# A change to a kernel

A Trainium2 kernel in raw Bass. Each change is traced through the code before it is run; then its result is given, and at the end why.

## The inputs

From the reference program:

~~~python
kernel_name = 'mk_sandwich_d2_jaxref_r4_b7c72c'
~~~

The reference program's inputs, by name, type and shape:

~~~text
L0_attn_x: float32 [8, 512, 512]
L0_ffn_factors: float32 [8, 512, 512]
L0_ffn_bias: float32 [512]
L1_attn_norm_scale: float32 [512]
L1_attn_split_scale: float32 [512]
L1_attn_Wq: float32 [512, 512]
L1_attn_Wk: float32 [128, 512]
L1_attn_Wv: float32 [128, 512]
L1_attn_Wo: float32 [512, 512]
L1_ffn_gate_w: float32 [1408, 512]
L1_ffn_up_w: float32 [1408, 512]
L1_ffn_down_w: float32 [512, 1408]
L1_ffn_gate_s: float32 [1408]
L1_ffn_up_s: float32 [1408]
L1_ffn_down_s: float32 [512]
~~~

## The kernel

This version passes the check below. Parts that the changes do not touch are left out, as marked.

~~~python
from contextlib import ExitStack
import concourse.bass as bass
from concourse import mybir
P = 128
B = 8
N = 512
T = N // P
HEADS = 8
GROUPS = 2
DH = 64
HPG = HEADS // GROUPS
INTER = 1408
# ... lines 13 to 26 left out
def rows_of(dram, b):
    if isinstance(b, int):
        return dram[b, :, :].rearrange("(t p) n -> p t n", p=P)
    return dram[bass.ds(b, 1), :, :].rearrange("a (t p) n -> p (a t) n", p=P)
# ... lines 31 to 34 left out
        last = nc.tensor.matmul(out, lhsT, rhs, start=(n == 0), stop=(n == len(pairs) - 1))
# ... lines 36 to 56 left out
def row_scales(nc, s, pool, mv, ve, rs, shift, exponent, step, at):
    nc.gpsimd.tensor_scalar(ve, mv[:, :, 1], EPS, None, ALU.add)
    nc.gpsimd.tensor_scalar(shift, mv[:, :, 0], -1.0, None, ALU.mult).then_inc(step, 1)
    pool.wait_ge(step, at + 1)
    nc.gpsimd.tensor_tensor(rs, ve, exponent, ALU.pow).then_inc(step, 1)
    pool.wait_ge(step, at + 2)
    return nc.gpsimd.tensor_tensor(shift, shift, rs, ALU.mult)
class FirstNorm:
    def __init__(self, nc, s, stack, name):
        def sb(what, shape):
            return stack.enter_context(nc.sbuf_tensor(f"{name}_{what}", shape, F32, side="right"))
        def sem(what):
            return s.stack.enter_context(nc.semaphore(f"{name}_{what}"))
        self.bn, self.mv = sb("bn", [P, T, 6]), sb("mv", [P, T, 2])
        self.ve, self.rs, self.shift = sb("ve", [P, T]), sb("rs", [P, T]), sb("shift", [P, T])
        self.own_bn, self.stats = sem("own_bn"), sem("stats")
        self.pool_step, self.scales = sem("pool_step"), sem("scales")
    def statistics(self, nc, dve, tiles):
        for t in range(T):
            last = nc.vector.bn_stats(self.bn[:, t, :], tiles[t])
        last.then_inc(self.own_bn, 1)
        dve.wait_ge(self.own_bn, 1)
        for t in range(T):
            last = nc.vector.bn_aggr(self.mv[:, t, :], self.bn[:, t, :])
        last.then_inc(self.stats, 1)
    def row_scales(self, nc, s, pool):
        pool.wait_ge(self.stats, 1)
        row_scales(nc, s, pool, self.mv, self.ve[:, :], self.rs[:, :], self.shift[:, :],
                   s.minus_half[:, :], self.pool_step, 0).then_inc(self.scales, 1)
def column_attention(nc, s, x_in, factors, following):
    with ExitStack() as ctx:
        def sb(name, shape, dt=F32):
            return ctx.enter_context(nc.sbuf_tensor(name, shape, dt))
        def sem(name):
            return s.stack.enter_context(nc.semaphore("a0_" + name))
# ... lines 92 to 101 left out
        bn = sb("bn", [P, T, 6])
        mv = sb("mv", [P, T, 2])
# ... lines 104 to 117 left out
        x_loaded = [sem("x_loaded0"), sem("x_loaded1")]
        factor_loaded, factor_used = sem("factor_loaded"), sem("factor_used")
        own_bn, stats = sem("own_bn"), sem("stats")
        pool_step, scales = sem("pool_step"), sem("scales")
# ... lines 122 to 127 left out
        ctx_normed, added = sem("ctx_normed"), sem("added")
# ... lines 129 to 131 left out
        def _(sp):
            def load_x(b, p):
                dst = s.x[:, b * T:(b + 1) * T, :] if isinstance(b, int) else s.x[:, bass.ds(b * T, T), :]
                sp.dma_start(dst, rows_of(x_in, b)).then_inc(x_loaded[p], 16)
            load_x(0, 0)
            def load(b, p, first, last):
                if not last:
                    sp.wait_ge(x_loaded[p], (b - p) * 8 + 16)
                    load_x(b + 1, 1 - p)
                if first:
                    sp.dma_start(s.factor_sum[:, :, :], rows_of(factors, b)).then_inc(factor_loaded, 16)
                else:
                    sp.wait_ge(factor_loaded, b * 16)
                    sp.wait_ge(factor_used, b)
                    sp.dma_start(factor[:, :, :], rows_of(factors, b)).then_inc(factor_loaded, 16)
            over_batches(sp, load)
        @block.gpsimd
        def _(pool):
            pool.sem_inc(added, 2)
            def scales_of(b):
                wait_alone(pool, s, stats, b + 1)
                row_scales(nc, s, pool, mv, ve[:, :], rs[:, :], shift[:, :], s.minus_half[:, :],
                           pool_step, b * 2).then_inc(scales, 1)
# ... lines 155 to 162 left out
            def output_scales(b):
                wait_alone(pool, s, ostats, b + 1)
                row_scales(nc, s, pool, omv, ove[:, :], ors[:, :], oshift[:, :], s.minus_half[:, :],
                           opool, b * 2).then_inc(oscales, 1)
            def add(b, t):
                pool.wait_ge(ctx_normed, b * T + t + 1 + T)
                x = tile_of(s.x, b * T + t)
                nc.gpsimd.tensor_tensor(x, x, normed[:, t % 2, :], ALU.add).then_inc(added, 1)
# ... lines 171 to 179 left out
                        scales_of(b + 1)
                    if before == 2:
                        add(b - 2, t)
                if not last:
                    for t in range(T):
                        lo_of(b + 1, 1 - p, t)
            over_batches_two_behind(pool, body)
# ... lines 187 to 194 stand in the diff
            def exp(b, p, t):
                act.wait_ge(max_ready, b * T + t + 1)
                if not (isinstance(b, int) and b == 0):
                    act.wait_ge(turn_ready, b * 8 - 4 + t + 1 )
                nc.scalar.activation(prob[:, t, :], score[t % 2][:, :], ACT.Exp,
                                     bias=neg_max[:, p * T + t:p * T + t + 1], scale=1.0,
                                     accum_out=row_sum[:, p * T + t:p * T + t + 1]).then_inc(exp_ready, 1)
# ... lines 202 to 207 left out
            def norm(b, t):
# ... lines 209 to 212 left out
                else:
                    act.wait_ge(added, b * T + t + 1)
                nc.scalar.activation(normed[:, t % 2, :], context[t][:, :], ACT.Identity,
                                     bias=oshift[:, t:t + 1], scale=ors[:, t:t + 1]).then_inc(ctx_normed, 1)
# ... lines 217 to 229 left out
        def _(dve):
            def stats_of(b, p):
                n = b // 2 if isinstance(b, int) else None
                dve.wait_ge(x_loaded[p], (b - p) * 8 + 16)
                for t in range(T):
                    last = nc.vector.bn_stats(bn[:, t, :], tile_of(s.x, b * T + t))
                last.then_inc(own_bn, 1)
                wait_alone(dve, s, own_bn, b + 1)
                for t in range(T):
                    last = nc.vector.bn_aggr(mv[:, t, :], bn[:, t, :])
                last.then_inc(stats, 1)
            def normalised(b, p, tiles):
                if tiles[0] == 0:
                    dve.wait_ge(scales, b + 1)
                for t in tiles:
                    nc.vector.tensor_scalar(xn[:, p, t, :], tile_of(s.x, b * T + t), mv[:, t, 0:1],
# ... lines 246 to 264 left out
            def output_stats(b, t):
                dve.wait_ge(ctx_ready, (b + 1) * T + t + 1)
                last = nc.vector.bn_stats(obn[:, t, :], context[t][:, :])
                if t == T - 1:
                    last.then_inc(own_obn, 1)
                    wait_alone(dve, s, own_obn, b + 1)
                    for t in range(T):
                        last = nc.vector.bn_aggr(omv[:, t, :], obn[:, t, :])
                    last.then_inc(ostats, 1)
            stats_of(0, 0)
            normalised(0, 0, range(T))
            hi_of_xn(0, 0)
            def body(b, p, first, last):
                for t in range(T):
                    maximum(b, p, t)
                    lo_of(b, p, t)
                    if t == 0 and not last:
                        stats_of(b + 1, 1 - p)
# ... lines 283 to 289 left out
                                                ALU.add).then_inc(factor_used, 1)
                    if t >= 2 and not last:
                        normalised(b + 1, 1 - p, (0, 1) if t == 2 else (2, 3))
                    inverse(b, p, t)
                if not last:
                    hi_of_xn(b + 1, 1 - p)
                for t in range(T):
                    if not first:
# ... lines 298 to 307 stand in the diff
                nc.vector.tensor_tensor(x, x, normed[:, t % 2, :], ALU.add).then_inc(last_added, 1)
        @block.tensor
        def _(pe):
            def scores(b, p, t, first):
                if t == 0:
                    pe.wait_ge(xh_ready, (b + 1) * T)
                    pe.wait_ge(xl_ready, (b + 1) * T)
                if not (first and t < 2):
# ... lines 316 to 320 left out
            def turn(b, p, g, first):
# ... lines 322 to 327 left out
                for k in range(T):
                    at = slice(k * P, (k + 1) * P)
                    src = xn[:, p, g, at] if g < T else prob[:, g - T, at]
                    last = nc.tensor.transpose(turned[g % 2][:, at], src, s.identity[:, :])
# ... lines 332 to 342 left out
                for t in range(T):
                    scores(b, p, t, first)
                    turn(b, p, t, first)
                for t in range(T):
                    if not first:
                        contexts(b - 1, 1 - p, t)
                    turn(b, p, T + t, first)
# ... lines 350 to 356 stand in the diff
        def sem(name):
            return s.stack.enter_context(nc.semaphore("f0_" + name))
        mh = sb("mh", [P, T, N], F32R)
        ml = sb("ml", [P, T, N], F32R)
        bias_rows = sb("bias_rows", [P, N])
        xn = sb("xn2", [P, 2, T, N])
        xth = sb("xth2", [P, 2, T, N], F32R)
# ... lines 364 to 366 left out
        bn, mv, ve, rs, shift = norm_in.bn, norm_in.mv, norm_in.ve, norm_in.rs, norm_in.shift
# ... lines 368 to 372 left out
        turned = [ctx.enter_context(nc.psum_tensor(f"turned2_{i}", [P, N], F32)) for i in range(2)]
        mix = [ctx.enter_context(nc.psum_tensor(f"mix{i}", [P, N], F32)) for i in range(T)]
        bias_loaded, weights = sem("bias_loaded"), sem("weights")
        own_bn, stats, pool_step, scales = norm_in.own_bn, norm_in.stats, norm_in.pool_step, norm_in.scales
        xn_ready, turn_ready, hi_ready, lo_ready = (
            sem("xn_ready"), sem("turn_ready"), sem("hi_ready"), sem("lo_ready"))
        mix_ready, mixed_ready, own_obn, ostats, opool, oscales = (
# ... lines 380 to 387 stand in the diff
            sp.dma_start(bias_rows[:, :], bias.partition_broadcast(P)).then_inc(bias_loaded, 16)
            fetch(sp, "start")
            def store(b, p, first, last):
                if last:
                    sp.wait_ge(first_stored, 16)
                    fetch(sp, "stored")
                    sp.wait_ge(last_added, T)
# ... lines 395 to 402 stand in the diff
            def scales_of(b):
                if not (isinstance(b, int) and b == 0):
                    pool.wait_ge(xn_ready, b * T)
                wait_alone(pool, s, stats, b + 1)
                row_scales(nc, s, pool, mv, ve[:, :], rs[:, :], shift[:, :], s.minus_half[:, :],
                           pool_step, b * 2).then_inc(scales, 1)
            def output_scales(b):
                wait_alone(pool, s, ostats, b + 1)
                row_scales(nc, s, pool, omv, ove[:, :], ors[:, :], oshift[:, :], s.minus_half[:, :],
                           opool, b * 2).then_inc(oscales, 1)
            def add(b, t):
                pool.wait_ge(normed_ready, b * T + t + 1 + T)
                x = tile_of(s.x, b * T + t)
                nc.gpsimd.tensor_tensor(x, x, normed[:, t % 2, :], ALU.add).then_inc(added, 1)
# ... lines 417 to 432 left out
        def _(act):
            act.sem_inc(normed_ready, T)
            def normalised(b, p):
                act.wait_ge(scales, b + 1)
                if not (isinstance(b, int) and b < 2):
                    act.wait_ge(turn_ready, (b - 1) * T)
                for t in range(T):
                    nc.scalar.activation(xn[:, p, t, :], tile_of(s.x, b * T + t), ACT.Identity,
                                         bias=shift[:, t:t + 1], scale=rs[:, t:t + 1]).then_inc(xn_ready, 1)
# ... lines 442 to 447 left out
            def norm(b, t):
# ... lines 449 to 452 left out
                else:
                    act.wait_ge(added, b * T + t + 1)
                nc.scalar.activation(normed[:, t % 2, :], mixed[:, t, :], ACT.Identity,
                                     bias=oshift[:, t:t + 1], scale=ors[:, t:t + 1]).then_inc(normed_ready, 1)
# ... lines 457 to 471 left out
        def _(dve):
            def tile_stats(b, t):
                if t == 0 and not (isinstance(b, int) and b == 0):
                    dve.wait_ge(stats, b)
                tile = nc.vector.bn_stats(bn[:, t, :], tile_of(s.x, b * T + t))
                if t == T - 1:
                    tile.then_inc(own_bn, 1)
            def stats_of(b):
                if not (isinstance(b, int) and b == 0):
                    dve.wait_ge(scales, b)
                wait_alone(dve, s, own_bn, b + 1)
                for t in range(T):
                    last = nc.vector.bn_aggr(mv[:, t, :], bn[:, t, :])
                last.then_inc(stats, 1)
# ... lines 486 to 502 left out
            def output_stats(b):
                wait_alone(dve, s, own_obn, b + 1)
                for t in range(T):
                    last = nc.vector.bn_aggr(omv[:, t, :], obn[:, t, :])
                last.then_inc(ostats, 1)
            dve.sem_inc(mixed_ready, T)
            def body(b, p, first, last):
                for t in range(T):
                    lo_of(b, p, t)
                    if t < 2 and not last:
                        tile_stats(b + 1, 2 * t)
                        tile_stats(b + 1, 2 * t + 1)
                        if t == 1:
                            stats_of(b + 1)
                    if not first:
                        mixed_of(b - 1, t)
                        tile_output_stats(b - 1, t)
                if first:
                    dve.wait_ge(weights, 1)
                    nc.vector.tensor_tensor(ml[:, :, :], s.factor_sum[:, :, :], mh[:, :, :].bitcast(F32),
                                            ALU.subtract).then_inc(weights, 1)
# ... lines 524 to 529 stand in the diff
            output_stats(B - 1)
            for t in range(T):
                dve.wait_ge(normed_ready, B * T + t + 1)
                x = tile_of(s.x, (B - 1) * T + t)
                nc.vector.tensor_tensor(x, x, normed[:, t % 2, :], ALU.add).then_inc(last_added, 1)
        @block.tensor
        def _(pe):
            def turn(b, p, t, first):
# ... lines 538 to 562 left out
def prepare(nc, s):
    s.identity = s.stack.enter_context(nc.sbuf_tensor("identity", [P, P], F32))
    s.minus_half = s.stack.enter_context(nc.sbuf_tensor("minus_half", [P, T], F32))
    s.minus_one = s.stack.enter_context(nc.sbuf_tensor("minus_one", [P, T], F32))
    s.eps_rms = s.stack.enter_context(nc.sbuf_tensor("eps_rms", [P, T], F32))
    s.plus_half = s.stack.enter_context(nc.sbuf_tensor("plus_half", [P, T], F32))
    s.waits_passed = s.stack.enter_context(nc.semaphore("waits_passed"))
    zeroed = s.stack.enter_context(nc.semaphore("identity_zeroed"))
# ... lines 571 to 618 left out
SHARES, END = side_schedule()
AHEAD = sum(name[0] in "hkv" or name == "q0" for name in NAMES)
WO = [END[f"wo{t}"] for t in range(T)]
RESIDUAL = [at - 1 for at in WO]
NORM = [WO[-1] + 4 + t for t in range(T)]
# ... lines 624 to 643 left out
    return not drain and (not last or name in ("q1", "q2", "q3"))
def attention_fetch(nc, s, stack, norm_scale, split_scale, wq_t, wk_t, wv_t, wo_t, x_in):
    def sb(name, shape):
        return stack.enter_context(nc.sbuf_tensor("g_" + name, shape, F32, side="right"))
# ... lines 648 to 651 left out
    s.w_loaded = s.stack.enter_context(nc.semaphore("a1_w_loaded"))
    s.x_first_loaded = s.stack.enter_context(nc.semaphore("a1_x_first_loaded"))
    def fetch(sp, when):
        if when == "start":
            for dst, src in ((s.prob[:, :, :], wq_t), (s.total[:, :, :], wo_t),
                             (blocks_of(s.out_sum[:, 0, :]), wk_t), (blocks_of(s.out_sum[:, 1, :]), wv_t)):
                sp.dma_start(dst, src.rearrange("(k p) n -> p k n", p=P)).then_inc(s.w_loaded, 16)
            for dst, src in ((s.feature[:, 0, :], norm_scale), (s.feature[:, 1, :], split_scale)):
                sp.dma_start(dst, src).then_inc(s.w_loaded, 16)
# ... lines 661 to 667 stand in the diff
        def sem(name):
            return s.stack.enter_context(nc.semaphore("a1_" + name))
        def bank(name):
            return ctx.enter_context(nc.psum_tensor("g_" + name, [P, N], F32))
        KV = GROUPS * DH
        wqh, wql = sb("wqh", [P, T, N], F32R), sb("wql", [P, T, N], F32R)
        wkh, wkl = sb("wkh", [P, T, KV], F32R), sb("wkl", [P, T, KV], F32R)
# ... lines 675 to 677 left out
        hth, htl = sb("hth", [P, T, N], F32R), sb("htl", [P, T, N], F32R)
        res = sb("res", [P, T, N])
        h = sb("h", [P, 2, N])
        q = sb("q", [P, HEADS, N], F32R)
        kh, kl = sb("kh", [P, 2, GROUPS, N], F32R), sb("kl", [P, 2, GROUPS, N], F32R)
        v = sb("v", [P, 2, T, GROUPS, 2 * DH], F32R)
        pth, ptl = sb("pth", [P, 2, T, N], F32R), sb("ptl", [P, 2, T, N], F32R)
# ... lines 685 to 691 stand in the diff
        rms, inv_rms = sb("rms", [P, T]), sb("inv_rms", [P, T])
        hs, hshift = sb("hs", [P, T]), sb("hshift", [P, T])
        obn, omv = sb("obn", [P, T, 6]), sb("omv", [P, T, 2])
        ove, ors, oshift = sb("ove", [P, T]), sb("ors", [P, T]), sb("oshift", [P, T])
        neg_max, row_sum, inv_sum = sb("neg_max", [P, 4]), sb("row_sum", [P, 4]), sb("inv_sum", [P, 4])
        score = [bank("score0"), bank("score1")]
        turned = [bank("turned0"), bank("turned1")]
        output = [bank("output0"), bank("output1")]
        side = [bank("side0"), bank("side1")]
        scaled, w_hi, w_lo = sem("scaled"), sem("w_hi"), sem("w_lo")
        scaled_step = sem("scaled_step")
# ... lines 703 to 709 stand in the diff
        inv_ready, prob_ready = sem("inv_ready"), sem("prob_ready")
        turn_ready, hi_ready, lo_ready = sem("turn_ready"), sem("hi_ready"), sem("lo_ready")
        out_ready, part_ready, sum_ready = sem("out_ready"), sem("part_ready"), sem("sum_ready")
        oh_ready, ol_ready, k_repeated = sem("oh_ready"), sem("ol_ready"), sem("k_repeated")
        xn_ready, total_ready = sem("xn_ready"), sem("total_ready")
        ostats, opool, oscales = sem("ostats"), sem("opool"), sem("oscales")
        normed_ready, added = sem("normed_ready"), sem("added")
# ... lines 717 to 721 left out
        def _(sp):
            def store(b):
                if isinstance(b, int) and b == B - 1:
                    sp.wait_ge(last_added, T)
                else:
                    sp.wait_ge(added, (b + 2) * T)
                sp.dma_start(rows_of(x_out, b), res[:, :, :]).then_inc(stored, 16)
            def body(b, p, first, last):
                if not last:
                    if not first:
                        sp.wait_ge(h_ready, b * T)
                        sp.wait_ge(x_loaded[1 - p], (b + 1 - (1 - p)) * 8)
                    sp.dma_start(x[:, 1 - p, :, :], rows_of(x_in, b + 1)).then_inc(x_loaded[1 - p], 16)
                if not first:
                    sp.wait_ge(stored, b * 16)
                    sp.dma_start(res[:, :, :], rows_of(x_in, b - 1)).then_inc(res_loaded, 16)
                    if last:
                        sp.wait_ge(h_ready, B * T)
# ... lines 740 to 746 stand in the diff
            store(B - 1)
        @block.gpsimd
        def _(pool):
            pool.sem_inc(added, T)
            pool.sem_inc(ol_ready, T)
            def scales_of(b, p, part):
                at = b * 6
                if part == 0:
# ... lines 755 to 759 left out
                    wait_alone(pool, s, stats, b + 1)
                    nc.gpsimd.tensor_scalar(var[:, 0, :], mv[:, :, 1], EPS, None, ALU.add)
                    nc.gpsimd.tensor_copy(var[:, 1, :], mv[:, :, 1])
                    nc.gpsimd.tensor_scalar(shift[:, :], mv[:, :, 0], -1.0, None, ALU.mult).then_inc(pool_step, 1)
                    pool.wait_ge(pool_step, at + 1)
                    nc.gpsimd.tensor_tensor(power[:, :, :], var[:, :, :], exponents[:, :, :],
                                            ALU.pow).then_inc(pool_step, 1)
                    pool.wait_ge(pool_step, at + 2)
                    nc.gpsimd.tensor_tensor(shift[:, :], shift[:, :], power[:, 0, :], ALU.mult)
                elif part == 1:
                    nc.gpsimd.tensor_tensor(rms[:, :], power[:, 1, :], power[:, 0, :], ALU.mult).then_inc(pool_step, 1)
                    pool.wait_ge(pool_step, at + 3)
                    nc.gpsimd.tensor_tensor(rms[:, :], rms[:, :], s.eps_rms[:, :], ALU.add).then_inc(pool_step, 1)
                    pool.wait_ge(pool_step, at + 4)
                    nc.gpsimd.tensor_tensor(inv_rms[:, :], rms[:, :], s.minus_one[:, :],
                                            ALU.pow).then_inc(pool_step, 1)
                    pool.wait_ge(pool_step, at + 5)
                    nc.gpsimd.tensor_tensor(hs[:, :], power[:, 0, :], inv_rms[:, :], ALU.mult).then_inc(pool_step, 1)
                    nc.gpsimd.tensor_tensor(hshift[:, :], shift[:, :], inv_rms[:, :],
                                            ALU.mult).then_inc(scales, 1)
            def keep_scales(b, p):
                if not isinstance(b, int) or b > 1:
                    pool.wait_ge(xn_ready, (b - 1) * T)
                wait_alone(pool, s, scales, b + 1)
# ... lines 784 to 801 left out
            def output_scales(b):
                wait_alone(pool, s, ostats, b + 1)
                row_scales(nc, s, pool, omv, ove[:, :], ors[:, :], oshift[:, :], s.minus_half[:, :],
                           opool, b * 2).then_inc(oscales, 1)
            def add(b, t):
                pool.wait_ge(normed_ready, b * T + t + 1)
                nc.gpsimd.tensor_tensor(res[:, t, :], res[:, t, :], total[:, t, :],
                                        ALU.add).then_inc(added, 1)
# ... lines 810 to 817 left out
            def step(b, p, u, first, last, drain):
# ... lines 819 to 828 left out
                if u == WO[-1] + 2 and not first:
# ... lines 830 to 832 left out
                if not last and not drain:
                    if u in SCALES:
                        scales_of(b + 1, 1 - p, SCALES.index(u))
                    if u == WO[-1] + 1:
                        keep_scales(b + 1, 1 - p)
            def body(b, p, first, last):
                for u in range(UNITS):
# ... lines 840 to 847 stand in the diff
                if t == 0:
                    act.wait_ge(scales, b + 1)
                nc.scalar.activation(h[:, t % 2, :], x[:, p, t, :], ACT.Identity, bias=hshift[:, t:t + 1],
                                     scale=hs[:, t:t + 1]).then_inc(h_ready, 1)
            def hi_of(b, p, name):
                act.wait_ge(side_ready, side_use(b, name) + 1)
                src = side[side_at(name)]
                if name[0] == "h":
                    t = int(name[1])
                    last = nc.scalar.copy(hth[:, :, t * P:(t + 1) * P], blocks_of(src[:, :]))
                elif name[0] == "q":
                    m = int(name[1])
                    for e, half in enumerate(HALF):
                        last = nc.scalar.copy(q[half, 2 * m + e, :], src[half, :])
                elif name == "k":
                    for g in range(GROUPS):
                        for half in HALF:
                            last = nc.scalar.copy(kh[half, 1 - p, g, :], src[HALF[g], :])
                else:
                    last = nc.scalar.copy(v[:, 1 - p, :, :, 0:DH],
                                          src[:, :].rearrange("p (t g d) -> p t g d", t=T, g=GROUPS))
# ... lines 869 to 874 left out
            def exp(g, u, first):
# ... lines 876 to 879 left out
                nc.scalar.activation(prob[:, at, :], score[u % 2][:, :], ACT.Exp, bias=neg_max[:, at:at + 1],
# ... lines 881 to 883 left out
                nc.scalar.copy(v_lo_part[:, hd % 2, :], output[hd % 2][HALF[1], :]).then_inc(part_ready, 1)
            def norm(b, t):
                if t == 0:
                    act.wait_ge(oscales, b + 1)
                nc.scalar.activation(total[:, t, :], total[:, t, :], ACT.Identity,
                                     bias=oshift[:, t:t + 1], scale=ors[:, t:t + 1]).then_inc(normed_ready, 1)
            raw_k, raw_v = blocks_of(out_sum[:, 0, :]), blocks_of(out_sum[:, 1, :])
# ... lines 891 to 896 stand in the diff
                hi_of(-1, 1, f"h{t}")
                if t < 2:
                    h_of(0, 0, t + 2)
            act.wait_ge(scaled, 2)
            nc.scalar.copy(wqh[:, :, :], prob[:, :, :]).then_inc(w_hi, 1)
            hi_of(-1, 1, "k")
            nc.scalar.copy(woh[:, :, :], total[:, :, :]).then_inc(w_hi, 1)
# ... lines 904 to 937 left out
        def _(dve):
            def stats_of(b, p, t):
                if t == 0:
                    dve.wait_ge(x_loaded[p], (b - p) * 8 + 16)
                    if not is_first(b):
                        dve.wait_ge(stats, b)
                last = nc.vector.bn_stats(bn[:, t, :], x[:, p, t, :])
                if t == T - 1:
                    last.then_inc(own_bn, 1)
                    if not is_first(b):
                        dve.wait_ge(scales, b)
                    wait_alone(dve, s, own_bn, b + 1)
                    for t in range(T):
                        last = nc.vector.bn_aggr(mv[:, t, :], bn[:, t, :])
                    last.then_inc(stats, 1)
            def lo_of(b, p, name):
                dve.wait_ge(side_hi, side_split(b, name))
                src = side[side_at(name)]
                if name[0] == "h":
                    cols = slice(int(name[1]) * P, (int(name[1]) + 1) * P)
                    last = nc.vector.tensor_tensor(htl[:, :, cols], blocks_of(src[:, :]),
                                                   hth[:, :, cols].bitcast(F32), ALU.subtract)
                elif name[0] == "q":
                    m = int(name[1])
                    for e, half in enumerate(HALF):
                        last = nc.vector.tensor_tensor(q[HALF[1 - e], 2 * m + e, :], src[half, :],
                                                       q[half, 2 * m + e, :].bitcast(F32), ALU.subtract)
                elif name == "k":
                    for g in range(GROUPS):
                        last = nc.vector.tensor_tensor(kl[HALF[g], 1 - p, g, :], src[HALF[g], :],
                                                       kh[HALF[g], 1 - p, g, :].bitcast(F32), ALU.subtract)
                else:
                    last = nc.vector.tensor_tensor(v[:, 1 - p, :, :, DH:],
                                                   src[:, :].rearrange("p (t g d) -> p t g d", t=T, g=GROUPS),
                                                   v[:, 1 - p, :, :, 0:DH].bitcast(F32), ALU.subtract)
                last.then_inc(side_free, 1)
            def total_of(b, use, t):
                dve.wait_ge(side_ready, use + 1)
                dve.wait_ge(xn_ready, b * T + t + 1)
                dve.wait_ge(added, b * T + t + 1)
# ... lines 978 to 987 left out
                dve.wait_ge(part_ready, b * HEADS + hd + 1)
                m = hd // 2
                if hd % 2 == 0 and not (is_first(b) and hd >= 0):
                    dve.wait_ge(ol_ready, b * T + m + 1)
                nc.vector.tensor_tensor(out_sum[HALF[hd % 2], m % T, :], output[hd % 2][HALF[0], :],
                                        v_lo_part[:, hd % 2, :], ALU.add).then_inc(sum_ready, 1)
            def hi_of_output(b, m):
# ... lines 995 to 1002 stand in the diff
            dve.wait_ge(scaled_step, 1)
            raw_k, raw_v = blocks_of(out_sum[:, 0, :]), blocks_of(out_sum[:, 1, :])
            for k in range(T):
                for w in (raw_k, raw_v):
                    last = nc.vector.tensor_scalar(w[:, k, :], w[:, k, :], feature[:, 2, k:k + 1], None, ALU.mult)
            last.then_inc(scaled, 1)
            for k in range(T):
# ... lines 1010 to 1023 left out
            def step(b, p, u, first, last, drain):
# ... lines 1025 to 1053 left out
                        hi_of_output(b, m)
                    if at - UNITS == u and not first:
                        hi_of_output(b - 1, m)
                for t, at in enumerate(STATS):
                    if at == u and not last and not drain:
                        stats_of(b + 1, 1 - p, t)
            def body(b, p, first, last):
                for u in range(UNITS):
# ... lines 1062 to 1070 stand in the diff
        @block.tensor
        def _(pe):
            def side_bank(use):
                if not (isinstance(use, int) and use < 2):
                    pe.wait_ge(side_free, use - 1)
            def turn_h(b, use, t):
                side_bank(use)
                pe.wait_ge(h_ready, b * T + t + 1)
# ... lines 1079 to 1160 left out
            for u in range(WO[-1] + 1):
# ... lines 1162 to 1167 left out
def ffn_fetch(nc, s, gate_t, up_t, down_t, x_in):
    s.ffn_x_loaded = s.stack.enter_context(nc.semaphore("f1_x_first_loaded"))
    s.ffn_raw_loaded = s.stack.enter_context(nc.semaphore("f1_raw_first_loaded"))
    def fetch(sp):
        sp.dma_start(s.x_pair[:, 0, :, :], rows_of(x_in, 0)).then_inc(s.ffn_x_loaded, 16)
        for j, src in enumerate((gate_t, up_t, down_t)):
            sp.dma_start(s.x_pair[:, 1, j, :], src[0, :, :]).then_inc(s.ffn_raw_loaded, 16)
    return fetch
def gated_ffn(nc, s, gate_t, up_t, down_t, gate_s, up_s, down_s, x_in, out, norm_in):
    with ExitStack() as ctx:
        def sb(name, shape, dt=F32):
            return ctx.enter_context(nc.sbuf_tensor("f_" + name, shape, dt))
        def sem(name):
            return s.stack.enter_context(nc.semaphore("f1_" + name))
        def bank(name):
            return ctx.enter_context(nc.psum_tensor("f_" + name, [P, N], F32))
# ... lines 1184 to 1195 left out
        bn, mv, ve, rs, shift = norm_in.bn, norm_in.mv, norm_in.ve, norm_in.rs, norm_in.shift
# ... lines 1197 to 1203 left out
        x_loaded, stored = [s.ffn_x_loaded, sem("x_loaded1")], sem("stored")
        own_bn, stats, pool_step, scales = norm_in.own_bn, norm_in.stats, norm_in.pool_step, norm_in.scales
# ... lines 1206 to 1211 left out
        normed, added = sem("normed"), sem("added")
# ... lines 1213 to 1218 left out
        def _(sp):
            sp.wait_ge(s.attended_stored, (B + 1) * 16)
            for dst, src in ((inner_scale[:, 0, :], gate_s), (inner_scale[:, 1, :], up_s),
                             (down_scale[:, :], down_s.partition_broadcast(P))):
                sp.dma_start(dst, src).then_inc(scale_loaded, 16)
            for i in range(1, IT):
                if i >= 2:
                    sp.wait_ge(wl_ready, i - 1)
                for j, src in enumerate((gate_t, up_t, down_t)):
                    sp.dma_start(raw[i % 2][:, j, :], src[i, :, :]).then_inc(raw_loaded[i % 2], 16)
            sp.wait_ge(wl_ready, IT)
            sp.dma_start(x[:, 1, :, :], rows_of(x_in, 1)).then_inc(x_loaded[1], 16)
            sp.wait_ge(lo_step, 2)
            sp.dma_start(lo_row[:, :], lo_column[:, :]).then_inc(lo_turned, 16)
            def store(b, p):
                sp.wait_ge(added, (b + 2) * T)
                sp.dma_start(rows_of(out, b), x[:, p, :, :]).then_inc(stored, 16)
            def body(b, p, first, last):
                if not first:
                    store(b - 1, 1 - p)
                if not last and not first:
                    sp.wait_ge(stored, b * 16)
                    sp.dma_start(x[:, 1 - p, :, :], rows_of(x_in, b + 1)).then_inc(x_loaded[1 - p], 16)
            over_batches(sp, body)
            for t in range(T):
                sp.wait_ge(last_added, t + 1)
                sp.dma_start(out[B - 1, t * P:(t + 1) * P, :], x[:, (B - 1) % 2, t, :]).then_inc(stored, 16)
            sp.wait_ge(stored, (B - 1 + T) * 16)
        @block.gpsimd
        def _(pool):
            def scales_of(b):
                if not is_first(b):
                    pool.wait_ge(xn_ready, b * T)
                wait_alone(pool, s, stats, b + 1)
                row_scales(nc, s, pool, mv, ve[:, :], rs[:, :], shift[:, :], s.minus_half[:, :],
                           pool_step, b * 2).then_inc(scales, 1)
# ... lines 1255 to 1258 left out
            def output_scales(b):
                wait_alone(pool, s, ostats, b + 1)
                row_scales(nc, s, pool, omv, ove[:, :], ors[:, :], oshift[:, :], s.minus_half[:, :],
                           opool, b * 2).then_inc(oscales, 1)
            def add(b, p, t):
                pool.wait_ge(normed, b * T + t + 1)
                nc.gpsimd.tensor_tensor(x[:, p, t, :], x[:, p, t, :], y[:, t, :], ALU.add).then_inc(added, 1)
            pool.sem_inc(added, T)
# ... lines 1267 to 1281 left out
        def _(act):
            def normalised(b, p):
                act.wait_ge(scales, b + 1)
                if not is_first(b):
                    act.wait_ge(turn_ready, b * T)
                for t in range(T):
                    nc.scalar.activation(xn[:, t, :], x[:, p, t, :], ACT.Identity, bias=shift[:, t:t + 1],
# ... lines 1289 to 1302 left out
            def norm(b, t):
                if t == 0:
                    act.wait_ge(oscales, b + 1)
                nc.scalar.activation(y[:, t, :], y[:, t, :], ACT.Identity, bias=oshift[:, t:t + 1],
# ... lines 1307 to 1327 left out
        def _(dve):
            def stats_of(b, p):
                dve.wait_ge(x_loaded[p], (b - p) * 8 + 16)
                if not is_first(b):
                    dve.wait_ge(stats, b)
                for t in range(T):
                    last = nc.vector.bn_stats(bn[:, t, :], x[:, p, t, :])
                last.then_inc(own_bn, 1)
                if not is_first(b):
                    dve.wait_ge(scales, b)
                wait_alone(dve, s, own_bn, b + 1)
                for t in range(T):
                    last = nc.vector.bn_aggr(mv[:, t, :], bn[:, t, :])
                last.then_inc(stats, 1)
# ... lines 1342 to 1359 left out
            def y_of(b, t):
                dve.wait_ge(down_used, (b + 1) * IT)
                dve.wait_ge(added, b * T + t + 1)
                nc.vector.tensor_tensor(y[:, t, :], down[t][:, :], down_scale[:, :], ALU.mult).then_inc(y_ready, 1)
            def output_stats(b):
                for t in range(T):
                    dve.wait_ge(y_ready, b * T + t + 1)
                    last = nc.vector.bn_stats(obn[:, t, :], y[:, t, :])
                last.then_inc(own_obn, 1)
                wait_alone(dve, s, own_obn, b + 1)
                for t in range(T):
                    last = nc.vector.bn_aggr(omv[:, t, :], obn[:, t, :])
                last.then_inc(ostats, 1)
# ... lines 1373 to 1375 left out
            def body(b, p, first, last):
                for i in range(IT):
# ... lines 1378 to 1393 left out
                    if i == 0 and not first:
                        output_stats(b - 1)
                    if i == (IT - 1 if first else 8) and not last:
                        stats_of(b + 1, 1 - p)
# ... lines 1398 to 1409 left out
            output_stats(B - 1)
# ... lines 1411 to 1475 left out
def four_blocks(nc, x_in, factors, bias, norm_scale, split_scale, wq_t, wk_t, wv_t, wo_t,
                gate_t, up_t, down_t, gate_s, up_s, down_s, out):
    x_mixed = nc.dram_tensor("x_mixed", [B, N, N], F32).ap()
    x_attended = nc.dram_tensor("x_attended", [B, N, N], F32).ap()
    with ExitStack() as stack:
        s = Shared()
        s.stack = stack
        prepare(nc, s)
        started = stack.enter_context(ExitStack())
        with ExitStack() as resident:
# ... lines 1486 to 1498 stand in the diff
           L1_attn_Wq, L1_attn_Wk, L1_attn_Wv, L1_attn_Wo,
           L1_ffn_gate_w, L1_ffn_up_w, L1_ffn_down_w, L1_ffn_gate_s, L1_ffn_up_s, L1_ffn_down_s):
    import numpy as np
    import concourse.bacc as bacc
    from concourse.bass_utils import run_bass_kernel_spmd
    def per_partition(v):
        return v.reshape(-1, P).T
    def inner_tiles(w):
        return w.reshape(IT, P, T, P).transpose(0, 3, 2, 1).reshape(IT, P, N)
    arrays = {
        "x": L0_attn_x, "factors": L0_ffn_factors, "bias": L0_ffn_bias,
# ... lines 1510 to 1522 left out
~~~

## The check

Each version is built for the chip and then run in the instruction-level simulator with its race detector on. The run must end, and the outputs must be finite and agree with the reference within bounds. A version can fail by a data race, a semaphore race, a deadlock, NaN or inf, wrong values, a read of memory that it has not written, or a refusal by the build. The simulator fills memory that was never written with NaN and refuses most reads of bytes that still belong to an earlier tile.

## Change 1, to the kernel above

~~~diff
--- before.py
+++ after.py
@@ -187,8 +187,8 @@
             output_scales(B - 2)
             for t in range(T):
                 add(B - 2, t)
+            following.row_scales(nc, s, pool)
             output_scales(B - 1)
-            following.row_scales(nc, s, pool)
         @block.scalar
         def _(act):
             act.sem_inc(ctx_normed, T)
@@ -298,10 +298,10 @@
                         output_stats(b - 1, t)
                     lo_of(b, p, T + t)
             over_batches(dve, body)
-            for t in range(T):
-                output_stats(B - 1, t)
             dve.wait_ge(added, T + 2)
             following.statistics(nc, dve, [s.x[:, t, :] for t in range(T)])
+            for t in range(T):
+                output_stats(B - 1, t)
             for t in range(T):
                 dve.wait_ge(ctx_normed, B * T + t + 1)
                 x = tile_of(s.x, (B - 1) * T + t)
@@ -350,7 +350,7 @@
             over_batches(pe, body)
             for t in range(T):
                 contexts(B - 1, (B - 1) % 2, t)
-def linear_map(nc, s, bias, x_out, fetch, norm_in):
+def linear_map(nc, s, bias, x_out, fetch, norm_in, following):
     with ExitStack() as ctx:
         def sb(name, shape, dt=F32):
             return ctx.enter_context(nc.sbuf_tensor(name, shape, dt))
@@ -380,8 +380,8 @@
             sem("mix_ready"), sem("mixed_ready"), sem("own_obn"), sem("ostats"), sem("opool"), sem("oscales"))
         normed_ready, added = sem("normed_ready"), sem("added")
         last_added = sem("last_added")
-        first_stored, stored = sem("first_stored"), sem("stored")
-        s.mixed_stored = stored
+        first_stored, stored, last_stored = sem("first_stored"), sem("stored"), sem("last_stored")
+        s.mixed_stored = last_stored
         block = ctx.enter_context(nc.Block())
         @block.sync
         def _(sp):
@@ -395,8 +395,10 @@
                 else:
                     sp.wait_ge(added, (b + 1) * T + 2)
                 src = s.x[:, b * T:(b + 1) * T, :] if isinstance(b, int) else s.x[:, bass.ds(b * T, T), :]
-                sp.dma_start(rows_of(x_out, b), src).then_inc(first_stored if first else stored, 16)
+                sp.dma_start(rows_of(x_out, b), src).then_inc(
+                    first_stored if first else last_stored if last else stored, 16)
             over_batches(sp, store)
+            sp.wait_ge(stored, (B - 2) * 16)
         @block.gpsimd
         def _(pool):
             pool.sem_inc(added, 2)
@@ -524,6 +526,8 @@
                 if not first:
                     output_stats(b - 1)
             over_batches(dve, body)
+            dve.wait_ge(added, T + 2)
+            following.statistics(nc, dve, [s.x[:, t, :] for t in range(T)])
             for t in range(T):
                 mixed_of(B - 1, t)
                 tile_output_stats(B - 1, t)
@@ -661,7 +665,7 @@
         else:
             sp.dma_start(s.x_pair[:, 0, :, :], rows_of(x_in, 0)).then_inc(s.x_first_loaded, 16)
     return fetch
-def grouped_attention(nc, s, x_in, x_out, fetch, following):
+def grouped_attention(nc, s, x_in, x_out, fetch, norm_in, following):
     with ExitStack() as ctx:
         def sb(name, shape, dt=F32):
             return ctx.enter_context(nc.sbuf_tensor("g_" + name, shape, dt))
@@ -685,7 +689,7 @@
         v_lo_part = sb("v_lo_part", [DH, 2, N])
         oh, ol = sb("oh", [P, T, N], F32R), sb("ol", [P, T, N], F32R)
         xn = sb("xn", [P, 2, N])
-        bn, mv = sb("bn", [P, T, 6]), sb("mv", [P, T, 2])
+        bn, mv = norm_in.bn, norm_in.mv
         var, power, exponents = sb("var", [P, 2, T]), sb("power", [P, 2, T]), sb("exponents", [P, 2, T])
         shift = sb("shift", [P, T])
         kept = sb("kept", [P, 2, 2, T])
@@ -703,7 +707,7 @@
         x_loaded = [s.x_first_loaded, sem("x_loaded1")]
         res_loaded, stored = sem("res_loaded"), sem("stored")
         s.attended_stored = stored
-        own_bn, stats, pool_step, scales = sem("own_bn"), sem("stats"), sem("pool_step"), sem("scales")
+        own_bn, stats, pool_step, scales = norm_in.own_bn, norm_in.stats, sem("pool_step"), sem("scales")
         h_ready, kept_ready, exponents_set = sem("h_ready"), sem("kept_ready"), sem("exponents_set")
         side_ready, side_hi, side_free = sem("side_ready"), sem("side_hi"), sem("side_free")
         scored, max_ready, exp_ready = sem("scored"), sem("max_ready"), sem("exp_ready")
@@ -740,7 +744,7 @@
                         fetch(sp)
                     store(b - 1)
             sp.sem_inc(stored, 16)
-            sp.wait_ge(s.mixed_stored, (B - 1) * 16)
+            sp.wait_ge(s.mixed_stored, 16)
             over_batches(sp, body)
             sp.wait_ge(stored, B * 16)
             sp.dma_start(res[:, :, :], rows_of(x_in, B - 1)).then_inc(res_loaded, 16)
@@ -840,8 +844,9 @@
                     step(b, p, u, first, last, False)
             over_batches(pool, body)
             for u in range(WO[-1] + 3):
+                if u == WO[1]:
+                    following.row_scales(nc, s, pool)
                 step(B, 0, u, False, True, True)
-            following.row_scales(nc, s, pool)
         @block.scalar
         def _(act):
             def h_of(b, p, t):
@@ -891,6 +896,7 @@
             act.wait_ge(scaled, 1)
             nc.scalar.copy(wkh[:, :, :], raw_k)
             nc.scalar.copy(wvh[:, :, :], raw_v).then_inc(w_hi, 1)
+            act.wait_ge(x_loaded[0], 16)
             h_of(0, 0, 0)
             h_of(0, 0, 1)
             for t in range(T):
@@ -995,8 +1001,6 @@
                 dve.wait_ge(sum_ready, b * HEADS + 2 * m + 2)
                 nc.vector.tensor_copy(oh[:, m, :], out_sum[:, m, :]).then_inc(oh_ready, 1)
             dve.sem_inc(total_ready, 2)
-            for t in range(T):
-                stats_of(0, 0, t)
             dve.wait_ge(s.w_loaded, 6 * 16)
             nc.vector.tensor_tensor(feature[:, 2, :], feature[:, 0, :], feature[:, 1, :],
                                     ALU.mult).then_inc(scaled_step, 1)
@@ -1062,9 +1066,10 @@
                     step(b, p, u, first, last, False)
             over_batches(dve, body)
             for u in range(WO[-1] + 2):
+                if u == WO[0]:
+                    dve.wait_ge(s.ffn_x_loaded, 16)
+                    following.statistics(nc, dve, [x[:, 0, t, :] for t in range(T)])
                 step(B, 0, u, False, True, True)
-            dve.wait_ge(s.ffn_x_loaded, 16)
-            following.statistics(nc, dve, [x[:, 0, t, :] for t in range(T)])
             for t in range(T):
                 dve.wait_ge(normed_ready, (B - 1) * T + t + 1)
                 nc.vector.tensor_tensor(res[:, t, :], res[:, t, :], total[:, t, :], ALU.add).then_inc(last_added, 1)
@@ -1486,13 +1491,14 @@
             s.x = resident.enter_context(nc.sbuf_tensor("x_resident", [P, B * T, N], F32))
             s.factor_sum = resident.enter_context(nc.sbuf_tensor("factor_sum", [P, T, N], F32))
             mix_norm = FirstNorm(nc, s, stack, "f0_norm")
+            attention_norm = FirstNorm(nc, s, stack, "a1_norm")
             ffn_norm = FirstNorm(nc, s, stack, "f1_norm")
             column_attention(nc, s, x_in, factors, mix_norm)
             s.x_pair = stack.enter_context(nc.sbuf_tensor("x_pair", [P, 2, T, N], F32, side="right"))
             attention_start = attention_fetch(nc, s, started, norm_scale, split_scale, wq_t, wk_t, wv_t, wo_t, x_mixed)
-            linear_map(nc, s, bias, x_mixed, attention_start, mix_norm)
+            linear_map(nc, s, bias, x_mixed, attention_start, mix_norm, attention_norm)
         ffn_start = ffn_fetch(nc, s, gate_t, up_t, down_t, x_attended)
-        grouped_attention(nc, s, x_mixed, x_attended, ffn_start, ffn_norm)
+        grouped_attention(nc, s, x_mixed, x_attended, ffn_start, attention_norm, ffn_norm)
         started.close()
         gated_ffn(nc, s, gate_t, up_t, down_t, gate_s, up_s, down_s, x_attended, out, ffn_norm)
 def kernel(L0_attn_x, L0_ffn_factors, L0_ffn_bias, L1_attn_norm_scale, L1_attn_split_scale,
~~~

### Trace

1. The hunks, in order.
- Column attention, Pool: `following.row_scales` moves before `output_scales(B - 1)`.
- Column attention, DVE: `following.statistics` moves before the last `output_stats`.
- `linear_map` gains `following`.
- New semaphore `last_stored`; `s.mixed_stored` now names it.
- SP: the last store increments `last_stored`, and SP ends with `wait_ge(stored, (B - 2) * 16)`.
- `linear_map`, DVE: statistics of `s.x` tiles 0 to 3 into `attention_norm`.
- `grouped_attention` takes `norm_in`; `bn`, `mv`, `own_bn`, `stats` come from it.
- SP waits `mixed_stored` for 16.
- Pool and DVE: the FFN first-norm work moves into the drain loop, at `WO[1]` and `WO[0]`.
- ACT gains a wait on `x_loaded[0]`; DVE loses `stats_of(0, 0, t)`.
- `attention_norm` is created and passed.

2. Can the column-attention reordering form a cycle? DVE waits `added` for T + 2 = 6. Pool starts it at 2 and increments once per `add(b, t)`, so 6 means the four adds of batch 0. Those are issued in Pool's batch loop, before its tail. DVE then raises `following.stats`, Pool runs the row scales, and DVE goes on to `output_stats(B - 1, t)`, which needs only `ctx_ready` from TensorE. Pool's `output_scales(B - 1)` comes after, and ACT's last norm after that. Each wait points to work already issued ahead of it. The buffers that `following.statistics` and `following.row_scales` write are FirstNorm's own. No cycle.

3. Is `s.x` batch 0 final when `linear_map` takes its statistics? The new wait is `dve.wait_ge(added, T + 2)`. Here too `pool.sem_inc(added, 2)` is followed by one increment per add, so 6 means tiles 0 to 3 of batch 0 hold their final sums. The last batch is added by DVE into tiles 28 to 31. Nobody writes tiles 0 to 3 later in this block. The store DMA only reads them. The values are those stored to `x_mixed[0]`, so they are the values that attention previously loaded and measured.

4. Store counts with B = 8. First store: `first_stored` = 16. Six middle stores: `stored` = 96 = (8 - 2) * 16. Last: `last_stored` = 16. The old total of (B - 1) * 16 = 112 was six middle plus one last, so the split agrees. SP waits 96 at its block's end, then 16 on `last_stored` in attention. Attention's loads of `x_mixed` batches 1 to 7 all come after both on SP. Batch 0 is loaded by `fetch(sp, "stored")` after `first_stored`. Each wait is for the full sum of its semaphore, as the Trainium skill's DMA page demands (only the full increment means the data has landed).

5. Could the last store still be reading `s.x` when attention writes over the freed space? It could also be in flight before the change, since only SP waits for it. Batch 7 lies 56 to 64 KiB into `s.x`. `res` is loaded by SP after the wait. By the visible names, `wqh` through `htl` come ahead of `res`: 16 + 4 KiB, unseen lines 675 to 677, then 16 KiB. With `wvh`, `wvl`, `woh` and `wol` in the unseen lines (20 KiB), `res` begins at exactly 56 KiB. The exact layout is not printed. The removed tensors `bn` and `mv` stand after `xn`, so nothing in front of `res` shifts. Middle stores are now better protected than before. The removed DVE wait was on `x_loaded[0]`, which never covered the last store.

6. Attention's `bn` and `mv` handover. `statistics` writes `bn`, sets `own_bn` to 1, waits, writes `mv`, and sets `stats` to 1. In attention Pool does `wait_alone(pool, s, stats, b + 1)` with b = 0: met by 1. `stats_of(1, 1, 0)` waits `stats` for 1, then `own_bn` goes to 2 and `wait_alone(..., b + 1)` is 2; before `mv` is rewritten DVE waits `scales` for 1. Middle b = 4: `stats` 4, `own_bn` 5, `scales` 4. Last b = 7: 7, 8, 7. `scales` and `pool_step` stay attention's own and start at 0, which matches at = 0 for batch 0. The body of `wait_alone` is not printed, yet its arguments keep the old values.

7. Who now orders the first read of `x[:, 0]`? Formerly ACT got it through `scales` from the statistics. Now `scales` can be met before the load has landed, but `act.wait_ge(x_loaded[0], 16)` stands directly before `h_of(0, 0, 0)`. Later tiles follow on the same queue. Does a later load satisfy this wait by accident? Batch 2 is loaded into slot 0 only after SP sees `h_ready` for 4, and ACT raises that after its wait. For batch 2, DVE waits (2 - 0) * 8 + 16 = 32; batch 1 uses the other semaphore and 16. DVE no longer reads slot 0 for batch 0, so overwriting it needs only ACT's `h_ready`. Closed.

8. Does the first-norm work in the drain hang? DVE at `WO[0]` waits `ffn_x_loaded`. SP issues that in body(7), after `stored` for 112 (initial 16 plus batches 0 to 5) and `h_ready` for 32. Batch 5's adds belong to Pool's earlier batch loop, batch 7's `h` to ACT's loop; neither needs DVE's drain. Batch 0 of `x_attended` is stored by then.

9. Pool at `WO[1]` waits for statistics DVE issues at `WO[0]`. Does DVE need a Pool step at or past `WO[1]` first? `total_of(7, t)` waits `added` for 7 * 4 + t + 1 = 29 to 32, which is the initial 4 plus the adds of batches 0 to 6, the last of them made in body(7). Output splits `ol` must precede the `wo0` matmul, so Pool's share lies before `WO[1]`, as far as the shown names tell; lines 819 to 828 are left out. `ostats` is wanted only at `WO[-1] + 2`, after Pool is past its row scales.

10. Is `x[:, 0]` valid for that read? Batch 7 uses slot 1, and the fetch wrote slot 0 after all `h` were made; DVE's own earlier reads of it precede `scales` and hence `h_ready`. FFN norm buffers have no other user until the next block.

11. Resources: FirstNorm adds 96 + 32 + 3 * 16 = 176 bytes and four semaphores, plus `last_stored`, less two. Names `a1_norm_*` differ from `a1_*`. The totals cannot be formed from the printed lines. The new operations are `bn_stats` and `bn_aggr` on VectorE from SBUF, already used in that form.

12. Weighing: no fault follows from the printed lines. The riskiest new access is ACT's read of `x[:, 0]` without DVE's statistics in front, closed by `act.wait_ge(x_loaded[0], 16)`. The remaining doubt is in the unseen drain steps, the freed `s.x` and the semaphore budget. The forecast is a pass.

Verdict before the run: it passes the check (chance of passing: 80 in 100).

### Result

The version passed the check.

## Why change 1 passed

A near version failed with a data race:

~~~text
RaceCondition: Single-core race (core 0)
WRITE(g_wkh) without proper synchronization with prior op READ(x_resident) that updates f0_stored to 32, but this WRITE only waited on f0_stored >= 0. The prior op is SDMA packets on HWDGE queue of SP (qSPDynamicHW) engines 0,1,2,3,4,5,6,7,8,9,10,11,12,13,14,15 (#25 on engine 0).
[cut]
~~~

From that version to this one:

~~~diff
--- before.py
+++ after.py
@@ -381,6 +381,6 @@
         normed_ready, added = sem("normed_ready"), sem("added")
         last_added = sem("last_added")
-        first_stored, stored = sem("first_stored"), sem("stored")
-        s.mixed_stored = stored
+        first_stored, stored, last_stored = sem("first_stored"), sem("stored"), sem("last_stored")
+        s.mixed_stored = last_stored
         block = ctx.enter_context(nc.Block())
         @block.sync
@@ -396,6 +396,8 @@
                     sp.wait_ge(added, (b + 1) * T + 2)
                 src = s.x[:, b * T:(b + 1) * T, :] if isinstance(b, int) else s.x[:, bass.ds(b * T, T), :]
-                sp.dma_start(rows_of(x_out, b), src).then_inc(first_stored if first else stored, 16)
+                sp.dma_start(rows_of(x_out, b), src).then_inc(
+                    first_stored if first else last_stored if last else stored, 16)
             over_batches(sp, store)
+            sp.wait_ge(stored, (B - 2) * 16)
         @block.gpsimd
         def _(pool):
@@ -743,5 +745,5 @@
                     store(b - 1)
             sp.sem_inc(stored, 16)
-            sp.wait_ge(s.mixed_stored, (B - 1) * 16)
+            sp.wait_ge(s.mixed_stored, 16)
             over_batches(sp, body)
             sp.wait_ge(stored, B * 16)
~~~

The fragile place is ACT's early write of `wkh`, over bytes that `s.x` gave up. One batch of `s.x` is 4 * 512 * 4 bytes = 8 KiB per partition. With `wqh` and `wql` first at 8 KiB each, `wkh` likely starts at 16 KiB, on batch 2. The message agrees: the unfinished READ(x_resident) raises `f0_stored` to 32, and with the first store on `first_stored` that is batch 2's store.

The change removes `stats_of(0, 0, t)` from the DVE's path to `scaled`. Its wait on `x_loaded[0]` likely protected the passing kernel: that load is issued on SP behind the middle stores. The Trainium skill's DMA page says that, within one engine's queue, a later descriptor's completion implies that earlier ones finished reading. ACT's new wait on that load stands after the `wkh` copy.

Here `sp.wait_ge(stored, (B - 2) * 16)` waits for 96, six full middle stores, before SP leaves the block. `last_stored` keeps the last store's increments out of that count. The last store may still run. Its 56 to 64 KiB likely lie under `res`, which SP loads after `sp.wait_ge(s.mixed_stored, 16)`.

The deciding rule comes from the message and the DMA page: freed bytes that store DMAs on SP's queue read need, before another engine writes them, a completion wait that covers those DMAs.

On a chip. No chip run of this version is shown, and a pass in the simulator leaves that open.

The trace in hindsight. The forecast was right. Steps 4 and 5 carry it: the 96 + 16 count and the last store's place under `res` recount correctly. The real hazard is only brushed in step 5, "Middle stores are now better protected than before"; the `wkh` write is not traced, nor that the removed wait on `x_loaded[0]` likely covered the middle stores.

Step 12 is false in "The riskiest new access is ACT's read of `x[:, 0]`": the near version has that wait and fails at the write of `g_wkh` over batch 2.

Step 5's layout, step 6's `wait_alone` and step 9's drain order rested on left-out lines. The pass settles the doubts on build space, semaphore budget and drain deadlock, for the checker only.

To carry over. When a change removes an early wait on a load, check whether that wait also ordered earlier store DMAs on the same queue, and whether the next block's first writes reuse the bytes those stores read. Count the replacing wait on a semaphore that no uncounted store still in flight raises, unless that store was issued behind a wait for the counted ones.
